# A change to a kernel

A Trainium2 kernel in raw Bass. Each change is traced through the code before it is run; then its result is given, and at the end why.

## The kernel

This version passes the check below.

~~~python
from contextlib import ExitStack
import concourse.bass as bass
from concourse import mybir
F32 = mybir.dt.float32
F32R = mybir.dt.float32r
F16 = mybir.dt.float16
I32 = mybir.dt.int32
ALU = mybir.AluOpType
ACT = mybir.ActivationFunctionType
P = 128
HOT_TABLE = 1000
HOT_ROWS = 8
MAX_HOT = 8
DVE, SCALAR = 0, 1
def dlrm_tower(nc, dense, ids, tables, w1, b1, w2, b2, w3, y):
    B, D = dense.shape
    NF = len(tables)
    FEATS = NF + 1
    PAIRS = FEATS * NF // 2
    H1, H2 = w2.shape
    TILES = B // P
    UNITS = TILES // 2
    UNIT = 2 * P
    assert D == P and w1.shape[0] == 2 * D + PAIRS and TILES == 2 * UNITS and UNITS % 2 == 0
    HOT = []
    for f in reversed(range(NF - 1)):
        if len(HOT) < MAX_HOT and f + 1 not in HOT[:1] and tables[f].shape[0] == tables[f + 1].shape[0] == HOT_TABLE:
            HOT = [f, f + 1] + HOT
    COLD = [f for f in range(NF) if f not in HOT]
    NH, NC = len(HOT), len(COLD)
    HOT_P = HOT_TABLE // HOT_ROWS
    HOT_RUNS = NH // 2
    STAGES = 5
    assert NH % 2 == 0 and HOT_P <= P
    turned_features = [0] + [f + 1 for f in COLD]
    slot_of = {f: n for n, f in enumerate(turned_features)}
    cold = []
    for f in turned_features:
        if cold and len(cold[-1]) < 4 and cold[-1][-1] == f - 1:
            cold[-1].append(f)
        else:
            cold.append([f])
    COLD_RUNS = [cold, cold[:-1] + [cold[-1][:1], cold[-1][1:]] if HOT_RUNS % 2 else cold]
    NCOLD = [len(runs) for runs in COLD_RUNS]
    TURNS = sum(NCOLD)
    FIRST = (NCOLD[0] + 1) // 2
    GATHERS = [[f - 1 for run in cold[:FIRST] for f in run if f], [f - 1 for run in cold[FIRST:] for f in run]]
    assert len(cold[-1]) > 1 and (TURNS + HOT_RUNS) % 2 == 0
    SPAN = [slice(fields[0], fields[-1] + 1) for fields in GATHERS]
    PIECES = 8
    CUT = 5
    spaced = [[] for _ in range(PIECES)]
    for n in range(HOT_RUNS):
        spaced[n * PIECES // HOT_RUNS].append(("hot", n))
    for n in range(NCOLD[0]):
        spaced[n].append(("cold", n))
    eager = [[("hot", n) for n in range(HOT_RUNS)] + [("cold", 0)]] + [[("cold", n)] for n in range(1, NCOLD[0])]
    eager += [[]] * (PIECES - len(eager))
    second = [[("cold", n)] if n < NCOLD[1] else [] for n in range(PIECES)]
    assert NCOLD[1] <= PIECES
    def engine_of(kind, run):
        return DVE if kind == "cold" and run % 3 == 0 else SCALAR
    def number(first_unit):
        out, made = {}, [0, 0]
        for slot, plan in enumerate([eager if first_unit else spaced, second]):
            for piece in plan:
                for kind, run in piece:
                    who = engine_of(kind, run)
                    out[slot, kind, run] = (len(out) % 2, who, made[who])
                    made[who] += 1
        return out, made
    NUMBERED = {first: number(first)[0] for first in (True, False)}
    COPIES = number(False)[1]
    def is_first(u):
        return isinstance(u, int) and u == 0
    def plan_of(u, slot):
        return second if slot else eager if is_first(u) else spaced
    ROWS = 32
    GROUP = P // ROWS
    IN_BANK = 4
    GRAMS = 4
    COLS = FEATS - 1
    WIDE = GROUP * COLS
    Q = -(-COLS // GROUP)
    PQ = -(-PAIRS // P)
    K1 = PQ + 1
    M1, M2 = H1 // P, H2 // P
    HUSES = M1 + M2
    assert GRAMS * 2 * IN_BANK * GROUP == P and ROWS >= FEATS and IN_BANK * WIDE <= 512
    with ExitStack() as ctx:
        def sb(name, shape, dt=F32):
            return ctx.enter_context(nc.sbuf_tensor(name, shape, dt))
        def ps(name, shape, dt=F32):
            return ctx.enter_context(nc.psum_tensor(name, shape, dt))
        def sem(name):
            return ctx.enter_context(nc.semaphore(name))
        idx = sb("idx", [P, TILES + 2, NF], I32)
        idx_slot = sb("idx_slot", [P, 2, NF], I32)
        emb = sb("emb", [P, 2, NC + 1, D])
        ident = sb("ident", [P, P])
        xT = sb("xT", [P, 2, P, ROWS])
        denseT = [sb(f"denseT{i}", [P, UNIT]) for i in range(2)]
        held = sb("held", [P, NH, P])
        hot = sb("hot", [HOT_P, NH, 2, HOT_ROWS, D], F32R)
        onehot = [sb(f"onehot{i}", [HOT_P, HOT_ROWS, UNIT], F32R) for i in range(2)]
        row_of = sb("row_of", [HOT_P, HOT_ROWS])
        hot_idx = sb("hot_idx", [P, TILES, NH])
        hot_idxT = sb("hot_idxT", [P, B], F16)
        pick = sb("pick", [P, NH, P], F16)
        with nc.sbuf_tensor("stage", [HOT_P, STAGES, HOT_ROWS * D], F32) as stage:
            pass
        z = [sb(f"z{i}", [P, Q, UNIT]) for i in range(2)]
        z_pack = sb("z_pack", [P, PQ, UNIT])
        z_high = sb("z_high", [P, K1, UNIT], F32R)
        z_low = sb("z_low", [P, K1, UNIT], F32R)
        with nc.sbuf_tensor("wz", [P, K1, H1], F32) as wz:
            pass
        wz_low = sb("wz_low", [P, K1, H1], F32R)
        wz_high = sb("wz_high", [P, K1, H1], F32R)
        with nc.sbuf_tensor("w2s", [P, M1, H2], F32) as w2s:
            pass
        w2_low = sb("w2_low", [P, M1, H2], F32R)
        w2_high = sb("w2_high", [P, M1, H2], F32R)
        w3s = sb("w3s", [P, M2])
        b1s = sb("b1s", [P, M1])
        b2s = sb("b2s", [P, M2])
        with nc.sbuf_tensor("wd2", [P, H1], F32) as wd2, nc.sbuf_tensor("ones", [P, P], F32) as ones:
            pass
        h1_high = sb("h1_high", [P, M1, UNIT], F32R)
        h1_low = sb("h1_low", [P, M1, UNIT], F32R)
        h1 = sb("h1", [P, 2, UNIT])
        h2 = sb("h2", [P, M2, UNIT])
        y_sb = sb("y_sb", [P, TILES])
        t_ps = [ps(f"t_ps{i}", [P, 4, P]) for i in range(2)]
        g_ps = [ps(f"g_ps{i}", [P, 2, 512]) for i in range(2)]
        h_ps = ps("h_ps", [P, 512])
        s_ps = ps("s_ps", [P, 2, UNIT])
        idx_landed = sem("idx_landed")
        dense_landed = [sem(f"dense_landed{s}") for s in range(2)]
        gathered = [[sem(f"gathered{s}_{part}") for part in range(2)] for s in range(2)]
        table_landed = [sem(f"table_landed{s}") for s in range(STAGES)]
        wd_landed = sem("wd_landed")
        bias_landed = sem("bias_landed")
        ones_set = sem("ones_set")
        ident_ready = sem("ident_ready")
        rows_numbered = sem("rows_numbered")
        idx_pad_zero = sem("idx_pad_zero")
        pads_zero = sem("pads_zero")
        hot_idxT_zero = sem("hot_idxT_zero")
        wz_zero = sem("wz_zero")
        wd_summed = sem("wd_summed")
        weights_high = sem("weights_high")
        weights_cut = sem("weights_cut")
        hot_idx_ready = sem("hot_idx_ready")
        hot_idx_turned = sem("hot_idx_turned")
        hot_idxT_ready = sem("hot_idxT_ready")
        pick_ready = sem("pick_ready")
        table_high = sem("table_high")
        table_cut = sem("table_cut")
        idx_copied = sem("idx_copied")
        parts_begun = sem("parts_begun")
        loads_begun = sem("loads_begun")
        turned = sem("turned")
        spread = sem("spread")
        onehot_ready = sem("onehot_ready")
        looked_up = sem("looked_up")
        copied = [sem("copied_dve"), sem("copied_act")]
        held_moved = sem("held_moved")
        dense_high = sem("dense_high")
        dense_cut = sem("dense_cut")
        gram_done = sem("gram_done")
        z_dve = sem("z_dve")
        z_act = sem("z_act")
        z_packed = sem("z_packed")
        z_high_cut = sem("z_high_cut")
        z_cut = sem("z_cut")
        h_done = sem("h_done")
        h_ready = sem("h_ready")
        h_low_cut = sem("h_low_cut")
        y_done = sem("y_done")
        y_copied = sem("y_copied")
        y_stored = sem("y_stored")
        block = ctx.enter_context(nc.Block())
        dense_tiles = dense.rearrange("(p t) d -> p t d", t=TILES)
        PACK, row = [], 0
        for f in range(COLS):
            r0 = row
            while r0 < row + COLS - f:
                r1 = min(row + COLS - f, (r0 // P + 1) * P)
                PACK.append((r0 // P, r0 % P, r0 % P + r1 - r0, f, f + 1 + r0 - row))
                r0 = r1
            row += COLS - f
        @block.sync
        def _(sp):
            sp.dma_start(idx[:, 0:TILES, :], ids.rearrange("(p t) f -> p t f", t=TILES)).then_inc(idx_landed, 16)
            def load_dense(t, slot):
                sp.dma_start(emb[:, slot, 0, :], dense_tiles[:, bass.ds(t, 1), :].rearrange("p o d -> p (o d)")
                             ).then_inc(dense_landed[slot], 16)
            def load_next_dense(u, slot):
                sp.wait_ge(turned, TURNS * u + NCOLD[0] * slot + 1)
                sp.sem_inc(loads_begun, 1)
                load_dense(2 * u + 2 + slot, slot)
            def pack(u, parity):
                sp.wait_ge(z_dve, 2 * GRAMS * (u + 1))
                sp.sem_inc(loads_begun, 1)
                sp.wait_ge(z_act, 2 * GRAMS * (u + 1))
                sp.sem_inc(loads_begun, 1)
                if not is_first(u):
                    sp.wait_ge(z_cut, u)
                    sp.sem_inc(loads_begun, 1)
                for chunk, r0, r1, f, g in PACK:
                    part = ROWS * (f % GROUP) + g
                    sp.dma_start(z_pack[r0:r1, chunk, :], z[parity][part:part + r1 - r0, f // GROUP, :]
                                 ).then_inc(z_packed, 16)
            for h, f in enumerate(HOT):
                if h >= STAGES:
                    sp.wait_ge(table_cut, h - STAGES + 1)
                sp.dma_start(stage[:, h % STAGES, :], tables[f].rearrange("(p k) d -> p (k d)", k=HOT_ROWS)
                             ).then_inc(table_landed[h % STAGES], 16)
                if h == 1:
                    for slot in range(2):
                        load_dense(slot, slot)
            load_next_dense(0, 0)
            load_next_dense(0, 1)
            load_next_dense(1, 0)
            sp.wait_ge(pads_zero, 1)
            pack(0, 0)
            load_next_dense(1, 1)
            with sp.Fori(1, UNITS // 2 - 1) as v:
                for parity in range(2):
                    load_next_dense(2 * v + parity, 0)
                    pack(2 * v + parity - 1, 1 - parity)
                    load_next_dense(2 * v + parity, 1)
            load_next_dense(UNITS - 2, 0)
            pack(UNITS - 3, 1)
            load_next_dense(UNITS - 2, 1)
            pack(UNITS - 2, 0)
            pack(UNITS - 1, 1)
            sp.wait_ge(y_copied, UNITS + 1)
            sp.dma_start(y.rearrange("(p t) o -> p (t o)", t=TILES), y_sb[:]).then_inc(y_stored, 16)
            sp.wait_ge(y_stored, 16)
        @block.gpsimd
        def _(pool):
            pool.memset(ones[:], 1.0).then_inc(ones_set, 1)
            pool.wait_ge(ones_set, 1)
            pool.affine_select(out=ident[:], in_=ones[:], compare_op=ALU.is_equal, fill=0.0, base=0,
                               pattern=[[-1, P]], channel_multiplier=1).then_inc(ident_ready, 1)
            pool.iota(row_of[:], [[1, HOT_ROWS]], base=0, channel_multiplier=HOT_ROWS,
                      allow_small_or_imprecise_dtypes=True).then_inc(rows_numbered, 1)
            with pool.Fori(0, UNITS) as u:
                for slot in range(2):
                    for part in range(2):
                        pool.wait_ge(idx_copied, 4 * u + 2 * slot + part + 1)
                        pool.sem_inc(parts_begun, 1)
                        for f in GATHERS[part]:
                            pool.indirect_dma_start(
                                emb[:, slot, slot_of[f + 1], :], None, tables[f][:, :],
                                bass.IndirectOffsetOnAxis(ap=idx_slot[:, slot, f:f + 1], axis=0)
                            ).then_inc(gathered[slot][part], 16)
        @block.tensor
        def _(pe):
            def spread_indices(u, c):
                if not (is_first(u) and c == 0):
                    pe.wait_ge(onehot_ready, NH * u + 2 * c)
                for n in range(2):
                    last = pe.matmul(s_ps[:, n, :], pick[:, 2 * c + n, :], hot_idxT[:, bass.ds(UNIT * u, UNIT)],
                                     start=True, stop=True)
                last.then_inc(spread, 1)
            def look_up(u, c, bank):
                for n in range(2):
                    h = 2 * c + n
                    if is_first(u):
                        pe.wait_ge(table_cut, h + 1)
                    pe.wait_ge(onehot_ready, NH * u + h + 1)
                    if n == 1 and c + 1 < HOT_RUNS:
                        spread_indices(u, c + 1)
                    out = t_ps[bank][:, 2 * n:2 * n + 2, :].rearrange("d a s -> d (a s)")
                    for part in (1, 0):
                        for k in range(HOT_ROWS):
                            last = pe.matmul(out, hot[:, h, part, k, :], onehot[n][:, k, :],
                                             start=(part == 1 and k == 0), stop=(part == 0 and k == HOT_ROWS - 1))
                    last.then_inc(looked_up, 1)
            def turn(u, slot, run, bank):
                if run == 0:
                    pe.wait_ge(dense_landed[slot], 16 * (u + 1))
                if run in (0, FIRST):
                    part = run // FIRST
                    pe.wait_ge(gathered[slot][part], 16 * len(GATHERS[part]) * (u + 1))
                for n, f in enumerate(COLD_RUNS[slot][run]):
                    last = pe.transpose(t_ps[bank][:, n, :], emb[:, slot, slot_of[f], :], ident[:])
                last.then_inc(turned, 1)
            def fill(u, slot, kind, run):
                bank, _, _ = NUMBERED[is_first(u)][slot, kind, run]
                before = [k for k in NUMBERED[is_first(u)] if NUMBERED[is_first(u)][k][0] == bank]
                at = before.index((slot, kind, run))
                if at:
                    _, who, n = NUMBERED[is_first(u)][before[at - 1]]
                    pe.wait_ge(copied[who], COPIES[who] * u + n + 1)
                elif not is_first(u):
                    was = is_first(u - 1) if isinstance(u, int) else False
                    last = [k for k in NUMBERED[was] if NUMBERED[was][k][0] == bank][-1]
                    _, who, n = NUMBERED[was][last]
                    pe.wait_ge(copied[who], COPIES[who] * (u - 1) + n + 1)
                if kind == "hot":
                    look_up(u, run, bank)
                else:
                    turn(u, slot, run, bank)
            def gram(u, slot, i):
                m = 2 * GRAMS * u + GRAMS * slot + i // 2
                if i == 0:
                    for who in (DVE, SCALAR):
                        n = 1 + max(v[2] for k, v in NUMBERED[False].items() if k[0] <= slot and v[1] == who)
                        pe.wait_ge(copied[who], COPIES[who] * u + n)
                    if slot:
                        pe.wait_ge(held_moved, u + 1)
                if i % 2 == 0 and not (is_first(u) and slot == 0 and i < 4):
                    pe.wait_ge(z_dve, m - 1)
                    pe.wait_ge(z_act, m - 1)
                x = xT[:, slot]
                for n in range(IN_BANK):
                    s0 = GROUP * (IN_BANK * i + n)
                    last = pe.matmul(g_ps[i // 2 % 2][0:P - ROWS + FEATS, i % 2, n * WIDE:(n + 1) * WIDE],
                                     x[:, s0:s0 + GROUP, :].rearrange("d s f -> d (s f)")[:, 0:P - ROWS + FEATS],
                                     x[:, s0:s0 + GROUP, 0:COLS], start=True, stop=True)
                if i % 2 == 1:
                    last.then_inc(gram_done, 1)
            def in_parts(out, w_high, w_low, x_high, x_low, start, stop):
                pe.matmul(out, w_low, x_high, start=start, stop=False)
                pe.matmul(out, w_high, x_low, start=False, stop=False)
                return pe.matmul(out, w_high, x_high, start=False, stop=stop)
            def layers(u, i):
                out = h_ps[:, 0:UNIT]
                if i < M1:
                    if i == 0:
                        pe.wait_ge(y_copied, u + 1)
                        pe.wait_ge(z_cut, u + 1)
                        pe.wait_ge(dense_cut, u + 1)
                    else:
                        pe.wait_ge(h_ready, HUSES * u + i)
                    cols = slice(P * i, P * (i + 1))
                    for q in range(K1):
                        last = in_parts(out, wz_high[:, q, cols], wz_low[:, q, cols], z_high[:, q, :],
                                        z_low[:, q, :], q == 0, q == K1 - 1)
                    last.then_inc(h_done, 1)
                elif i < HUSES:
                    cols = slice(P * (i - M1), P * (i - M1 + 1))
                    pe.wait_ge(h_ready, HUSES * u + i)
                    if i == M1:
                        pe.wait_ge(h_low_cut, M1 * (u + 1) + 2)
                    for k in range(M1):
                        last = in_parts(out, w2_high[:, k, cols], w2_low[:, k, cols], h1_high[:, k, :],
                                        h1_low[:, k, :], k == 0, k == M1 - 1)
                    last.then_inc(h_done, 1)
                elif i == HUSES:
                    pe.wait_ge(h_ready, HUSES * (u + 1))
                    for tile in range(2):
                        for c in range(M2):
                            last = pe.matmul(h_ps[:, tile:tile + 1], h2[:, c, P * tile:P * (tile + 1)],
                                             w3s[:, c:c + 1], start=(c == 0), stop=(c == M2 - 1))
                    last.then_inc(y_done, 1)
            def step(u, slot, new=True, grams=True, done=True, ahead=True):
                for i in range(PIECES):
                    if new:
                        for kind, run in plan_of(u, slot)[i]:
                            fill(u, slot, kind, run)
                    if grams:
                        gram(u if slot else u - 1, 1 - slot, i)
                    if new and ahead and slot and i == 0:
                        spread_indices(u + 1, 0)
                    if slot and done:
                        layers(u - 2, i)
            pe.wait_ge(ident_ready, 1)
            pe.wait_ge(hot_idx_ready, 1)
            for t in range(TILES):
                c = t // 4
                last = pe.transpose(g_ps[c // 2][0:NH, c % 2, P * (t % 4):P * (t % 4 + 1)], hot_idx[:, t, :],
                                    ident[:])
            last.then_inc(hot_idx_turned, 1)
            pe.wait_ge(hot_idxT_ready, 1)
            pe.wait_ge(pick_ready, 1)
            spread_indices(0, 0)
            step(0, 0, grams=False)
            pe.wait_ge(pads_zero, 1)
            step(0, 1, done=False)
            step(1, 0)
            step(1, 1, done=False)
            pe.wait_ge(weights_cut, 2)
            pe.wait_ge(bias_landed, 64)
            with pe.Fori(2, UNITS - 1) as u:
                step(u, 0)
                step(u, 1)
            step(UNITS - 1, 0)
            step(UNITS - 1, 1, ahead=False)
            step(UNITS, 0, new=False)
            step(UNITS, 1, new=False, grams=False)
            step(UNITS + 1, 1, new=False, grams=False)
        def copy_bank(engine, copy, u, parity, slot, kind, run):
            bank, who, _ = NUMBERED[is_first(u)][slot, kind, run]
            if kind == "cold":
                engine.wait_ge(turned, TURNS * u + NCOLD[0] * slot + run + 1)
                runs = COLD_RUNS[slot][run]
                if run == 0:
                    if slot == 0 and not (isinstance(u, int) and u < 2):
                        engine.wait_ge(dense_cut, u - 1)
                    copy(denseT[parity][:, P * slot:P * (slot + 1)], t_ps[bank][:, 0, :])
                copy(xT[:, slot, :, runs[0]:runs[-1] + 1].rearrange("d s f -> d f s"),
                     t_ps[bank][:, 0:len(runs), :]).then_inc(copied[who], 1)
            else:
                engine.wait_ge(looked_up, NH * u + 2 * run + 2)
                f0, f1 = HOT[2 * run] + 1, HOT[2 * run + 1] + 1
                both = t_ps[bank][:].rearrange("d (h a) s -> d h a s", h=2)
                copy(xT[:, 0, :, f0:f1 + 1:f1 - f0].rearrange("d s f -> d f s"), both[:, :, 0, :])
                copy(held[:, 2 * run:2 * run + 2, :], both[:, :, 1, :]).then_inc(copied[who], 1)
        def copy_pairs(engine, copy, u, parity, slot, m, members, done):
            if slot == 0 and m == 0 and not (isinstance(u, int) and u < 2):
                engine.wait_ge(z_packed, 16 * len(PACK) * (u - 1))
            engine.wait_ge(gram_done, 2 * GRAMS * u + GRAMS * slot + m + 1)
            g = g_ps[m % 2][:, :, 0:IN_BANK * WIDE].rearrange("r e (n s c) -> r e n s c", n=IN_BANK, s=GROUP)
            size = 2 * GROUP * IN_BANK
            s0 = P * slot + size * m
            zz = z[parity][:, :, s0:s0 + size].rearrange("r q (e n s) -> r s e n q", e=2, s=GROUP)
            for s in members:
                for j in range(GROUP):
                    nq = -(-(COLS - j) // GROUP)
                    last = copy(zz[ROWS * j:ROWS * j + FEATS, s, :, :, 0:nq],
                                g[ROWS * s:ROWS * s + FEATS, :, :, s, j:j + GROUP * (nq - 1) + 1:GROUP])
            last.then_inc(done, 1)
        @block.vector
        def _(dve):
            dve.memset(idx[:, TILES:, :], 0).then_inc(idx_pad_zero, 1)
            dve.wait_ge(idx_landed, 16)
            for slot in range(2):
                for part in range(2):
                    dve.tensor_copy(idx_slot[:, slot, SPAN[part]], idx[:, slot, SPAN[part]]).then_inc(idx_copied, 1)
            for h, f in enumerate(HOT):
                last = dve.tensor_copy(hot_idx[:, :, h], idx[:, 0:TILES, f])
            last.then_inc(hot_idx_ready, 1)
            dve.memset(hot_idxT[:], 0.0).then_inc(hot_idxT_zero, 1)
            dve.wait_ge(ident_ready, 1)
            for h in range(NH):
                last = dve.tensor_copy(pick[:, h, :], ident[:, h:h + 1].to_broadcast([P, P]))
            last.then_inc(pick_ready, 1)
            dve.memset(wz[:, PQ - 1, :], 0.0).then_inc(wz_zero, 1)
            dve.sem_inc(h_low_cut, 2)
            def one_hot(u, h):
                dve.wait_ge(spread, HOT_RUNS * u + h // 2 + 1)
                if not (is_first(u) and h < 2):
                    dve.wait_ge(looked_up, NH * u + h - 1)
                here = s_ps[0:HOT_P, h % 2, :].unsqueeze(1).to_broadcast([HOT_P, HOT_ROWS, UNIT])
                rows = row_of[:].unsqueeze(2).to_broadcast([HOT_P, HOT_ROWS, UNIT])
                dve.tensor_tensor(onehot[h % 2][:], here, rows, ALU.is_equal).then_inc(onehot_ready, 1)
            def cut_table(h):
                dve.wait_ge(table_high, h + 1)
                part = hot[:, h].rearrange("p a k d -> p a (k d)")
                dve.tensor_tensor(part[:, 1, :], stage[:, h % STAGES, :], part[:, 0, :].bitcast(F32),
                                  ALU.subtract).then_inc(table_cut, 1)
            def cut_dense(u, parity):
                dve.wait_ge(dense_high, u + 1)
                dve.tensor_tensor(z_low[:, PQ, :], denseT[parity][:], z_high[:, PQ, :].bitcast(F32),
                                  ALU.subtract).then_inc(dense_cut, 1)
            def cut_z(u):
                dve.wait_ge(z_high_cut, u + 1)
                dve.tensor_tensor(z_low[:, 0:PQ, :], z_pack[:], z_high[:, 0:PQ, :].bitcast(F32),
                                  ALU.subtract).then_inc(z_cut, 1)
            def step(u, parity, slot, new=True, grams=True, done=True, ahead=True):
                if slot == 0 and done:
                    cut_dense(u - 2, parity)
                for i in range(PIECES):
                    if new:
                        for kind, run in plan_of(u, slot)[i]:
                            if kind == "hot" and run + 1 < HOT_RUNS:
                                one_hot(u, 2 * run + 2)
                                if is_first(u):
                                    one_hot(u, 2 * run + 3)
                        if i and slot == 0 and not is_first(u):
                            for kind, run in plan_of(u, slot)[i - 1]:
                                if kind == "hot" and run + 1 < HOT_RUNS:
                                    one_hot(u, 2 * run + 3)
                        for kind, run in plan_of(u, slot)[i]:
                            if engine_of(kind, run) == DVE:
                                copy_bank(dve, dve.tensor_copy, u, parity, slot, kind, run)
                    if grams and i % 2 == 1:
                        copy_pairs(dve, dve.tensor_copy, u if slot else u - 1, parity if slot else 1 - parity, 1 - slot,
                                   i // 2, (0, 1), z_dve)
                    if new and i in (FIRST - 1, NCOLD[slot] - 1):
                        part = int(i >= FIRST)
                        dve.wait_ge(turned, TURNS * u + NCOLD[0] * slot + i + 1)
                        dve.tensor_copy(idx_slot[:, slot, SPAN[part]], idx[:, bass.ds(2 * u + slot + 2, 1), SPAN[part]]
                                        .rearrange("p o f -> p (o f)")).then_inc(idx_copied, 1)
                    if slot == 0 and done and i == CUT:
                        cut_z(u - 2)
                    if slot and done and i < M1:
                        dve.wait_ge(h_ready, HUSES * (u - 2) + i + 1)
                        dve.tensor_tensor(h1_low[:, i, :], h1[:, i % 2, :], h1_high[:, i, :].bitcast(F32),
                                          ALU.subtract).then_inc(h_low_cut, 1)
                    if new and ahead and slot and i in (2, 4):
                        one_hot(u + 1, i // 2 - 1)
            dve.wait_ge(rows_numbered, 1)
            cut_table(0)
            one_hot(0, 0)
            cut_table(1)
            one_hot(0, 1)
            for h in range(2, NH):
                cut_table(h)
            dve.wait_ge(idx_pad_zero, 1)
            dve.memset(xT[:, :, :, FEATS:ROWS], 0.0)
            dve.wait_ge(table_cut, NH)
            dve.memset(z_pack[:, PQ - 1, :], 0.0).then_inc(pads_zero, 1)
            step(0, 0, 0, grams=False, done=False)
            dve.wait_ge(pads_zero, 1)
            step(0, 0, 1, done=False)
            dve.wait_ge(wd_landed, 64)
            dve.tensor_tensor(wz[:, PQ, :], wz[:, PQ, :], wd2[:], ALU.add).then_inc(wd_summed, 1)
            step(1, 1, 0, done=False)
            dve.wait_ge(weights_high, 2)
            dve.tensor_tensor(wz_low[:], wz[:], wz_high[:].bitcast(F32), ALU.subtract).then_inc(weights_cut, 1)
            dve.tensor_tensor(w2_low[:], w2s[:], w2_high[:].bitcast(F32), ALU.subtract).then_inc(weights_cut, 1)
            step(1, 1, 1, done=False)
            with dve.Fori(1, UNITS // 2 - 1) as v:
                for parity in range(2):
                    step(2 * v + parity, parity, 0)
                    step(2 * v + parity, parity, 1)
            step(UNITS - 2, 0, 0)
            step(UNITS - 2, 0, 1)
            step(UNITS - 1, 1, 0)
            step(UNITS - 1, 1, 1, ahead=False)
            step(UNITS, 0, 0, new=False)
            step(UNITS, 0, 1, new=False, grams=False)
            step(UNITS + 1, 1, 0, new=False, grams=False)
            step(UNITS + 1, 1, 1, new=False, grams=False)
        @block.scalar
        def _(act):
            act.dma_start(w2s[:], w2.rearrange("(m p) n -> p m n", p=P)).then_inc(bias_landed, 16)
            with nc.allow_non_contiguous_dma(reason="a few hundred words, once"):
                act.dma_start(b1s[:], b1.rearrange("(m p) -> p m", p=P)).then_inc(bias_landed, 16)
                act.dma_start(b2s[:], b2.rearrange("(m p) -> p m", p=P)).then_inc(bias_landed, 16)
                act.dma_start(w3s[:], w3.rearrange("(m p) o -> p (m o)", p=P)).then_inc(bias_landed, 16)
            act.sem_inc(y_copied, 1)
            def table_part(h):
                act.wait_ge(table_landed[h % STAGES], 16 * (h // STAGES + 1))
                act.copy(hot[:, h, 0].rearrange("p k d -> p (k d)"), stage[:, h % STAGES, :]).then_inc(table_high, 1)
            act.wait_ge(hot_idxT_zero, 1)
            act.wait_ge(hot_idx_turned, 1)
            for c in range(4):
                last = act.copy(hot_idxT[0:NH, 512 * c:512 * (c + 1)], g_ps[c // 2][0:NH, c % 2, :])
            last.then_inc(hot_idxT_ready, 1)
            for h in range(NH):
                table_part(h)
            act.dma_start(wd2[:], w1[D + PAIRS:2 * D + PAIRS, :]).then_inc(wd_landed, 16)
            act.dma_start(wz[:, PQ, :], w1[0:D, :]).then_inc(wd_landed, 16)
            act.dma_start(wz[:, 0:PQ - 1, :], w1[D:D + (PQ - 1) * P, :].rearrange("(q p) n -> p q n", p=P)).then_inc(wd_landed, 16)
            act.wait_ge(wz_zero, 1)
            act.dma_start(wz[0:PAIRS - (PQ - 1) * P, PQ - 1, :], w1[D + (PQ - 1) * P:D + PAIRS, :]).then_inc(wd_landed, 16)
            def cut_dense(u, parity):
                act.wait_ge(copied[DVE], COPIES[DVE] * u + NUMBERED[False][1, "cold", 0][2] + 1)
                act.copy(z_high[:, PQ, :], denseT[parity][:]).then_inc(dense_high, 1)
            def cut_z(u):
                act.wait_ge(z_packed, 16 * len(PACK) * (u + 1))
                act.copy(z_high[:, 0:PQ, :], z_pack[:]).then_inc(z_high_cut, 1)
            def move_held(u):
                act.wait_ge(copied[SCALAR], COPIES[SCALAR] * u + 1 + max(
                    v[2] for k, v in NUMBERED[is_first(u)].items() if k[1] == "hot"))
                h = 0
                while h < NH:
                    n = 1
                    while h + n < NH and HOT[h + n] == HOT[h] + n:
                        n += 1
                    f0 = HOT[h] + 1
                    last = act.copy(xT[:, 1, :, f0:f0 + n].rearrange("d s f -> d f s"), held[:, h:h + n, :])
                    h += n
                last.then_inc(held_moved, 1)
            def layers(u, i):
                if i < HUSES:
                    act.wait_ge(h_done, HUSES * u + i + 1)
                    if i < M1:
                        act.wait_ge(h_low_cut, M1 * u + i + 1)
                        act.activation(h1_high[:, i, :], h_ps[:, 0:UNIT], ACT.Relu, bias=b1s[:, i:i + 1])
                        act.activation(h1[:, i % 2, :], h_ps[:, 0:UNIT], ACT.Relu,
                                       bias=b1s[:, i:i + 1]).then_inc(h_ready, 1)
                    else:
                        act.activation(h2[:, i - M1, :], h_ps[:, 0:UNIT], ACT.Relu,
                                       bias=b2s[:, i - M1:i - M1 + 1]).then_inc(h_ready, 1)
                elif i == HUSES:
                    act.wait_ge(y_done, u + 1)
                    act.copy(y_sb[:, bass.ds(2 * u, 2)], h_ps[:, 0:2]).then_inc(y_copied, 1)
            def step(u, parity, slot, new=True, grams=True, done=True):
                if slot == 0 and done:
                    cut_dense(u - 2, parity)
                if slot and new:
                    move_held(u)
                for i in range(PIECES):
                    if new:
                        for kind, run in plan_of(u, slot)[i]:
                            if engine_of(kind, run) == SCALAR:
                                copy_bank(act, act.copy, u, parity, slot, kind, run)
                    if grams and i % 2 == 1:
                        copy_pairs(act, act.copy, u if slot else u - 1, parity if slot else 1 - parity, 1 - slot,
                                   i // 2, (2, 3), z_act)
                    if slot == 0 and done and i == CUT:
                        cut_z(u - 2)
                    if slot and done:
                        layers(u - 2, i)
            step(0, 0, 0, grams=False, done=False)
            act.wait_ge(pads_zero, 1)
            step(0, 0, 1, done=False)
            step(1, 1, 0, done=False)
            act.wait_ge(wd_summed, 1)
            act.copy(wz_high[:], wz[:]).then_inc(weights_high, 1)
            act.wait_ge(bias_landed, 64)
            act.copy(w2_high[:], w2s[:]).then_inc(weights_high, 1)
            step(1, 1, 1, done=False)
            with act.Fori(1, UNITS // 2 - 1) as v:
                for parity in range(2):
                    step(2 * v + parity, parity, 0)
                    step(2 * v + parity, parity, 1)
            step(UNITS - 2, 0, 0)
            step(UNITS - 2, 0, 1)
            step(UNITS - 1, 1, 0)
            step(UNITS - 1, 1, 1)
            step(UNITS, 0, 0, new=False)
            step(UNITS, 0, 1, new=False, grams=False)
            step(UNITS + 1, 1, 0, new=False, grams=False)
            step(UNITS + 1, 1, 1, new=False, grams=False)
def kernel(**inputs):
    import numpy as _np
    import concourse.bacc as _bacc
    from concourse import mybir as _mybir
    from concourse.bass_utils import run_bass_kernel_spmd as _run
    nc = _bacc.Bacc("TRN2", target_bir_lowering=False, num_devices=1)
    arrays, aps = {}, {}
    for name, value in inputs.items():
        a = _np.ascontiguousarray(value)
        arrays[f"in_{name}"] = a
        aps[name] = nc.dram_tensor(f"in_{name}", a.shape, _mybir.dt.from_np(a.dtype), kind="ExternalInput").ap()
    n_tables = aps["ids"].shape[1]
    y = nc.dram_tensor("out_y", (aps["ids"].shape[0], 1), _mybir.dt.float32, kind="ExternalOutput").ap()
    dlrm_tower(nc, aps["r_dense_features"], aps["ids"], [aps[f"tbl_{f}"] for f in range(n_tables)],
               aps["W_top1"], aps["b_top1"], aps["W_top2"], aps["b_top2"], aps["W_top3"], y)
    r = _run(nc, [arrays], core_ids=[0])
    return r.results[0]["out_y"]
~~~

## The check

Each version is built for the chip and then run in the instruction-level simulator with its race detector on. The run must end, and the outputs must be finite and agree with the reference within bounds. A version can fail by a data race, a semaphore race, a deadlock, NaN or inf, wrong values, a read of memory that it has not written, or a refusal by the build. The simulator fills memory that was never written with NaN and refuses most reads of bytes that still belong to an earlier tile.

## Change 1, to the kernel above

~~~diff
--- before.py
+++ after.py
@@ -54,12 +54,14 @@
         spaced[n * PIECES // HOT_RUNS].append(("hot", n))
     for n in range(NCOLD[0]):
         spaced[n].append(("cold", n))
-    eager = [[("hot", n) for n in range(HOT_RUNS)] + [("cold", 0)]] + [[("cold", n)] for n in range(1, NCOLD[0])]
-    eager += [[]] * (PIECES - len(eager))
+    eager = [[("cold", n)] if n < NCOLD[0] else [] for n in range(PIECES)]
+    eager[0] = [("hot", n) for n in range(HOT_RUNS // 2)] + eager[0]
+    for n in range(HOT_RUNS // 2, HOT_RUNS):
+        eager[FIRST + n - HOT_RUNS // 2].append(("hot", n))
     second = [[("cold", n)] if n < NCOLD[1] else [] for n in range(PIECES)]
     assert NCOLD[1] <= PIECES
     def engine_of(kind, run):
-        return DVE if kind == "cold" and run % 3 == 0 else SCALAR
+        return DVE if kind == "cold" and run == 0 else SCALAR
     def number(first_unit):
         out, made = {}, [0, 0]
         for slot, plan in enumerate([eager if first_unit else spaced, second]):
@@ -159,7 +161,7 @@
         table_cut = sem("table_cut")
         idx_copied = sem("idx_copied")
         parts_begun = sem("parts_begun")
-        loads_begun = sem("loads_begun")
+        sp_waited = sem("sp_waited")
         turned = sem("turned")
         spread = sem("spread")
         onehot_ready = sem("onehot_ready")
@@ -190,6 +192,9 @@
                 PACK.append((r0 // P, r0 % P, r0 % P + r1 - r0, f, f + 1 + r0 - row))
                 r0 = r1
             row += COLS - f
+        last_pack = emb[:, 0, 0:2 * PQ, :].rearrange("p (q t) d -> p q (t d)", q=PQ)
+        def layer_bank(i, two_banks):
+            return s_ps[:, 0, :] if two_banks and i % 2 else h_ps[:, 0:UNIT]
         @block.sync
         def _(sp):
             sp.dma_start(idx[:, 0:TILES, :], ids.rearrange("(p t) f -> p t f", t=TILES)).then_inc(idx_landed, 16)
@@ -198,19 +203,19 @@
                              ).then_inc(dense_landed[slot], 16)
             def load_next_dense(u, slot):
                 sp.wait_ge(turned, TURNS * u + NCOLD[0] * slot + 1)
-                sp.sem_inc(loads_begun, 1)
+                sp.sem_inc(sp_waited, 1)
                 load_dense(2 * u + 2 + slot, slot)
-            def pack(u, parity):
+            def pack(u, parity, out):
                 sp.wait_ge(z_dve, 2 * GRAMS * (u + 1))
-                sp.sem_inc(loads_begun, 1)
+                sp.sem_inc(sp_waited, 1)
                 sp.wait_ge(z_act, 2 * GRAMS * (u + 1))
-                sp.sem_inc(loads_begun, 1)
-                if not is_first(u):
+                sp.sem_inc(sp_waited, 1)
+                if out is z_pack and not is_first(u):
                     sp.wait_ge(z_cut, u)
-                    sp.sem_inc(loads_begun, 1)
+                    sp.sem_inc(sp_waited, 1)
                 for chunk, r0, r1, f, g in PACK:
                     part = ROWS * (f % GROUP) + g
-                    sp.dma_start(z_pack[r0:r1, chunk, :], z[parity][part:part + r1 - r0, f // GROUP, :]
+                    sp.dma_start(out[r0:r1, chunk, :], z[parity][part:part + r1 - r0, f // GROUP, :]
                                  ).then_inc(z_packed, 16)
             for h, f in enumerate(HOT):
                 if h >= STAGES:
@@ -224,18 +229,18 @@
             load_next_dense(0, 1)
             load_next_dense(1, 0)
             sp.wait_ge(pads_zero, 1)
-            pack(0, 0)
+            pack(0, 0, z_pack)
             load_next_dense(1, 1)
             with sp.Fori(1, UNITS // 2 - 1) as v:
                 for parity in range(2):
                     load_next_dense(2 * v + parity, 0)
-                    pack(2 * v + parity - 1, 1 - parity)
+                    pack(2 * v + parity - 1, 1 - parity, z_pack)
                     load_next_dense(2 * v + parity, 1)
             load_next_dense(UNITS - 2, 0)
-            pack(UNITS - 3, 1)
+            pack(UNITS - 3, 1, z_pack)
             load_next_dense(UNITS - 2, 1)
-            pack(UNITS - 2, 0)
-            pack(UNITS - 1, 1)
+            pack(UNITS - 2, 0, z_pack)
+            pack(UNITS - 1, 1, last_pack)
             sp.wait_ge(y_copied, UNITS + 1)
             sp.dma_start(y.rearrange("(p t) o -> p (t o)", t=TILES), y_sb[:]).then_inc(y_stored, 16)
             sp.wait_ge(y_stored, 16)
@@ -328,23 +333,25 @@
                 pe.matmul(out, w_low, x_high, start=start, stop=False)
                 pe.matmul(out, w_high, x_low, start=False, stop=False)
                 return pe.matmul(out, w_high, x_high, start=False, stop=stop)
-            def layers(u, i):
-                out = h_ps[:, 0:UNIT]
+            def layers(u, i, two_banks=False):
+                out = layer_bank(i, two_banks)
+                if i == 0:
+                    pe.wait_ge(y_copied, u + 1)
+                    pe.wait_ge(z_cut, u + 1)
+                    pe.wait_ge(dense_cut, u + 1)
+                elif not two_banks or i in (M1, HUSES):
+                    pe.wait_ge(h_ready, HUSES * u + i)
+                elif i > 1:
+                    pe.wait_ge(h_ready, HUSES * u + i - 1)
                 if i < M1:
-                    if i == 0:
-                        pe.wait_ge(y_copied, u + 1)
-                        pe.wait_ge(z_cut, u + 1)
-                        pe.wait_ge(dense_cut, u + 1)
-                    else:
-                        pe.wait_ge(h_ready, HUSES * u + i)
                     cols = slice(P * i, P * (i + 1))
                     for q in range(K1):
-                        last = in_parts(out, wz_high[:, q, cols], wz_low[:, q, cols], z_high[:, q, :],
-                                        z_low[:, q, :], q == 0, q == K1 - 1)
+                        rows = PAIRS - P * q if q == PQ - 1 else P
+                        last = in_parts(out, wz_high[0:rows, q, cols], wz_low[0:rows, q, cols],
+                                        z_high[0:rows, q, :], z_low[0:rows, q, :], q == 0, q == K1 - 1)
                     last.then_inc(h_done, 1)
                 elif i < HUSES:
                     cols = slice(P * (i - M1), P * (i - M1 + 1))
-                    pe.wait_ge(h_ready, HUSES * u + i)
                     if i == M1:
                         pe.wait_ge(h_low_cut, M1 * (u + 1) + 2)
                     for k in range(M1):
@@ -352,7 +359,6 @@
                                         h1_low[:, k, :], k == 0, k == M1 - 1)
                     last.then_inc(h_done, 1)
                 elif i == HUSES:
-                    pe.wait_ge(h_ready, HUSES * (u + 1))
                     for tile in range(2):
                         for c in range(M2):
                             last = pe.matmul(h_ps[:, tile:tile + 1], h2[:, c, P * tile:P * (tile + 1)],
@@ -390,10 +396,11 @@
                 step(u, 0)
                 step(u, 1)
             step(UNITS - 1, 0)
-            step(UNITS - 1, 1, ahead=False)
+            step(UNITS - 1, 1, done=False, ahead=False)
             step(UNITS, 0, new=False)
-            step(UNITS, 1, new=False, grams=False)
-            step(UNITS + 1, 1, new=False, grams=False)
+            for u in range(UNITS - 3, UNITS):
+                for i in range(HUSES + 1):
+                    layers(u, i, two_banks=True)
         def copy_bank(engine, copy, u, parity, slot, kind, run):
             bank, who, _ = NUMBERED[is_first(u)][slot, kind, run]
             if kind == "cold":
@@ -442,6 +449,7 @@
             last.then_inc(pick_ready, 1)
             dve.memset(wz[:, PQ - 1, :], 0.0).then_inc(wz_zero, 1)
             dve.sem_inc(h_low_cut, 2)
+            dve.memset(xT[:, :, :, FEATS:ROWS], 0.0)
             def one_hot(u, h):
                 dve.wait_ge(spread, HOT_RUNS * u + h // 2 + 1)
                 if not (is_first(u) and h < 2):
@@ -458,10 +466,14 @@
                 dve.wait_ge(dense_high, u + 1)
                 dve.tensor_tensor(z_low[:, PQ, :], denseT[parity][:], z_high[:, PQ, :].bitcast(F32),
                                   ALU.subtract).then_inc(dense_cut, 1)
-            def cut_z(u):
+            def cut_z(u, packed):
                 dve.wait_ge(z_high_cut, u + 1)
-                dve.tensor_tensor(z_low[:, 0:PQ, :], z_pack[:], z_high[:, 0:PQ, :].bitcast(F32),
+                dve.tensor_tensor(z_low[:, 0:PQ, :], packed, z_high[:, 0:PQ, :].bitcast(F32),
                                   ALU.subtract).then_inc(z_cut, 1)
+            def cut_h(u, i):
+                dve.wait_ge(h_ready, HUSES * u + i + 1)
+                dve.tensor_tensor(h1_low[:, i, :], h1[:, i % 2, :], h1_high[:, i, :].bitcast(F32),
+                                  ALU.subtract).then_inc(h_low_cut, 1)
             def step(u, parity, slot, new=True, grams=True, done=True, ahead=True):
                 if slot == 0 and done:
                     cut_dense(u - 2, parity)
@@ -472,6 +484,8 @@
                                 one_hot(u, 2 * run + 2)
                                 if is_first(u):
                                     one_hot(u, 2 * run + 3)
+                                    for h in range(2 * run + 4, min(2 * run + 6, NH)):
+                                        cut_table(h)
                         if i and slot == 0 and not is_first(u):
                             for kind, run in plan_of(u, slot)[i - 1]:
                                 if kind == "hot" and run + 1 < HOT_RUNS:
@@ -481,18 +495,16 @@
                                 copy_bank(dve, dve.tensor_copy, u, parity, slot, kind, run)
                     if grams and i % 2 == 1:
                         copy_pairs(dve, dve.tensor_copy, u if slot else u - 1, parity if slot else 1 - parity, 1 - slot,
-                                   i // 2, (0, 1), z_dve)
+                                   i // 2, (0,), z_dve)
                     if new and i in (FIRST - 1, NCOLD[slot] - 1):
                         part = int(i >= FIRST)
                         dve.wait_ge(turned, TURNS * u + NCOLD[0] * slot + i + 1)
                         dve.tensor_copy(idx_slot[:, slot, SPAN[part]], idx[:, bass.ds(2 * u + slot + 2, 1), SPAN[part]]
                                         .rearrange("p o f -> p (o f)")).then_inc(idx_copied, 1)
                     if slot == 0 and done and i == CUT:
-                        cut_z(u - 2)
+                        cut_z(u - 2, z_pack[:])
                     if slot and done and i < M1:
-                        dve.wait_ge(h_ready, HUSES * (u - 2) + i + 1)
-                        dve.tensor_tensor(h1_low[:, i, :], h1[:, i % 2, :], h1_high[:, i, :].bitcast(F32),
-                                          ALU.subtract).then_inc(h_low_cut, 1)
+                        cut_h(u - 2, i)
                     if new and ahead and slot and i in (2, 4):
                         one_hot(u + 1, i // 2 - 1)
             dve.wait_ge(rows_numbered, 1)
@@ -500,13 +512,12 @@
             one_hot(0, 0)
             cut_table(1)
             one_hot(0, 1)
-            for h in range(2, NH):
-                cut_table(h)
+            cut_table(2)
+            cut_table(3)
             dve.wait_ge(idx_pad_zero, 1)
-            dve.memset(xT[:, :, :, FEATS:ROWS], 0.0)
+            step(0, 0, 0, grams=False, done=False)
             dve.wait_ge(table_cut, NH)
             dve.memset(z_pack[:, PQ - 1, :], 0.0).then_inc(pads_zero, 1)
-            step(0, 0, 0, grams=False, done=False)
             dve.wait_ge(pads_zero, 1)
             step(0, 0, 1, done=False)
             dve.wait_ge(wd_landed, 64)
@@ -523,11 +534,18 @@
             step(UNITS - 2, 0, 0)
             step(UNITS - 2, 0, 1)
             step(UNITS - 1, 1, 0)
-            step(UNITS - 1, 1, 1, ahead=False)
-            step(UNITS, 0, 0, new=False)
-            step(UNITS, 0, 1, new=False, grams=False)
-            step(UNITS + 1, 1, 0, new=False, grams=False)
-            step(UNITS + 1, 1, 1, new=False, grams=False)
+            step(UNITS - 1, 1, 1, done=False, ahead=False)
+            step(UNITS, 0, 0, new=False, done=False)
+            for i in range(M1):
+                cut_h(UNITS - 3, i)
+            cut_dense(UNITS - 2, 0)
+            cut_z(UNITS - 2, z_pack[:])
+            for i in range(M1):
+                cut_h(UNITS - 2, i)
+            cut_dense(UNITS - 1, 1)
+            cut_z(UNITS - 1, last_pack)
+            for i in range(M1):
+                cut_h(UNITS - 1, i)
         @block.scalar
         def _(act):
             act.dma_start(w2s[:], w2.rearrange("(m p) n -> p m n", p=P)).then_inc(bias_landed, 16)
@@ -539,6 +557,8 @@
             def table_part(h):
                 act.wait_ge(table_landed[h % STAGES], 16 * (h // STAGES + 1))
                 act.copy(hot[:, h, 0].rearrange("p k d -> p (k d)"), stage[:, h % STAGES, :]).then_inc(table_high, 1)
+            act.wait_ge(ident_ready, 1)
+            act.copy(y_sb[:], ident[:, 0:TILES])
             act.wait_ge(hot_idxT_zero, 1)
             act.wait_ge(hot_idx_turned, 1)
             for c in range(4):
@@ -554,9 +574,9 @@
             def cut_dense(u, parity):
                 act.wait_ge(copied[DVE], COPIES[DVE] * u + NUMBERED[False][1, "cold", 0][2] + 1)
                 act.copy(z_high[:, PQ, :], denseT[parity][:]).then_inc(dense_high, 1)
-            def cut_z(u):
+            def cut_z(u, packed):
                 act.wait_ge(z_packed, 16 * len(PACK) * (u + 1))
-                act.copy(z_high[:, 0:PQ, :], z_pack[:]).then_inc(z_high_cut, 1)
+                act.copy(z_high[:, 0:PQ, :], packed).then_inc(z_high_cut, 1)
             def move_held(u):
                 act.wait_ge(copied[SCALAR], COPIES[SCALAR] * u + 1 + max(
                     v[2] for k, v in NUMBERED[is_first(u)].items() if k[1] == "hot"))
@@ -569,16 +589,17 @@
                     last = act.copy(xT[:, 1, :, f0:f0 + n].rearrange("d s f -> d f s"), held[:, h:h + n, :])
                     h += n
                 last.then_inc(held_moved, 1)
-            def layers(u, i):
+            def layers(u, i, two_banks=False):
+                out = layer_bank(i, two_banks)
                 if i < HUSES:
                     act.wait_ge(h_done, HUSES * u + i + 1)
                     if i < M1:
                         act.wait_ge(h_low_cut, M1 * u + i + 1)
-                        act.activation(h1_high[:, i, :], h_ps[:, 0:UNIT], ACT.Relu, bias=b1s[:, i:i + 1])
-                        act.activation(h1[:, i % 2, :], h_ps[:, 0:UNIT], ACT.Relu,
+                        act.activation(h1_high[:, i, :], out, ACT.Relu, bias=b1s[:, i:i + 1])
+                        act.activation(h1[:, i % 2, :], out, ACT.Relu,
                                        bias=b1s[:, i:i + 1]).then_inc(h_ready, 1)
                     else:
-                        act.activation(h2[:, i - M1, :], h_ps[:, 0:UNIT], ACT.Relu,
+                        act.activation(h2[:, i - M1, :], out, ACT.Relu,
                                        bias=b2s[:, i - M1:i - M1 + 1]).then_inc(h_ready, 1)
                 elif i == HUSES:
                     act.wait_ge(y_done, u + 1)
@@ -595,9 +616,9 @@
                                 copy_bank(act, act.copy, u, parity, slot, kind, run)
                     if grams and i % 2 == 1:
                         copy_pairs(act, act.copy, u if slot else u - 1, parity if slot else 1 - parity, 1 - slot,
-                                   i // 2, (2, 3), z_act)
+                                   i // 2, (1, 2, 3), z_act)
                     if slot == 0 and done and i == CUT:
-                        cut_z(u - 2)
+                        cut_z(u - 2, z_pack[:])
                     if slot and done:
                         layers(u - 2, i)
             step(0, 0, 0, grams=False, done=False)
@@ -616,11 +637,22 @@
             step(UNITS - 2, 0, 0)
             step(UNITS - 2, 0, 1)
             step(UNITS - 1, 1, 0)
-            step(UNITS - 1, 1, 1)
-            step(UNITS, 0, 0, new=False)
-            step(UNITS, 0, 1, new=False, grams=False)
-            step(UNITS + 1, 1, 0, new=False, grams=False)
-            step(UNITS + 1, 1, 1, new=False, grams=False)
+            step(UNITS - 1, 1, 1, done=False)
+            step(UNITS, 0, 0, new=False, done=False)
+            for i in range(M1):
+                layers(UNITS - 3, i, two_banks=True)
+            cut_dense(UNITS - 2, 0)
+            cut_z(UNITS - 2, z_pack[:])
+            for i in range(M1, HUSES + 1):
+                layers(UNITS - 3, i, two_banks=True)
+            for i in range(M1):
+                layers(UNITS - 2, i, two_banks=True)
+            cut_dense(UNITS - 1, 1)
+            for i in range(M1, HUSES + 1):
+                layers(UNITS - 2, i, two_banks=True)
+            cut_z(UNITS - 1, last_pack)
+            for i in range(HUSES + 1):
+                layers(UNITS - 1, i, two_banks=True)
 def kernel(**inputs):
     import numpy as _np
     import concourse.bacc as _bacc
~~~

### Trace

1. Hunks in order.
- `eager` is rebuilt: half the hot runs go in piece 0 and the rest follow cold runs from piece `FIRST`. `engine_of` gives DVE only cold run 0.
- `loads_begun` becomes `sp_waited`.
- New `last_pack` is a view of `emb[:, 0, 0:2*PQ, :]`. New `layer_bank` selects `h_ps` or `s_ps[:, 0, :]`.
- `pack` takes `out`, and its `z_cut` wait holds only for `z_pack`. The last pack writes `last_pack`.
- PE `layers` gets two banks, and chunk `PQ-1` contracts only `PAIRS - P*q` rows. The PE tail runs three layer groups after all grams.
- DVE: the `xT` pad memset moves up, `cut_table` moves into the first step, `copy_pairs` takes member 0 only, and the tail is rewritten.
- ACT: a dummy copy into `y_sb`, `copy_pairs` members 1..3, and a rewritten tail.

2. Sizes. The four 512-wide copies into `hot_idxT` give B = 2048, TILES = 16, UNITS = 8. NF is not printed. With 26 tables, FEATS = 27, PAIRS = 351, PQ = 3, K1 = 4. M1 = 4 and M2 = 2 are assumed, with NH = 8 and HOT_RUNS = 4. N stands for `len(PACK)`.

3. Does the new first-unit plan deadlock? DVE does cuts 0..3 and one-hots 0 and 1. At hot 0 it does one-hots 2 and 3, then cuts 4 and 5. At hot 1 it does one-hots 4 and 5, then cuts 6 and 7. ACT runs all eight `table_part` first, and those need loads 5..7, which need `table_cut` 1..3; DVE has issued those before any step. One-hot 6 waits `spread` >= 4. PE issues that in `look_up(0, 2)` after `onehot_ready` >= 6 and `table_cut` >= 6, both given earlier in DVE's stream. The cold run before it on PE waits only for ACT copies and gathers. The cycle does not close.

4. Is `stage` overwritten early by `z`, `z_pack` or `z_high`, which follow its released space? `step(0,0,0, grams=False)` writes no `z`. DVE then waits `table_cut` >= NH before `memset(z_pack...)`, which gives `pads_zero`. ACT, PE and SP each wait `pads_zero` before their first use of the results. The aliasing stays ordered.

5. The `xT` pads are zeroed earlier on DVE, still before the `pads_zero` increment that PE waits for. `y_sb` receives `ident` after `ident_ready`, and every column is rewritten on ACT before the `y_copied` wait for 9.

6. `copy_pairs` split: DVE reads PSUM partitions 0..26, ACT 32..58, 64..90 and 96..122. The quadrants differ. The Trainium skill's PSUM page states that different quadrants of a bank may be accessed together, so there is no collision.

7. Shortened contraction: chunk 2 uses 95 rows of both operands. `last_pack` rows 95..127 of chunk 2 hold old gathered rows; those are written, finite, and not contracted. `emb` slot 0 is free once the unit 7 slot 0 transposes finish. `pack(7)` waits `z_dve` and `z_act` >= 64, which follow the grams, which follow the copies of those transposes. The view's bytes are therefore safe.

8. Two-bank layers: i = 1 uses `s_ps`, whose last one-hot read was confirmed by `onehot_ready` in `look_up(7, 3)`. i = 2 waits `h_ready` 6u+1 (bank `h_ps` read), i = 3 waits 6u+2, i = 4 waits 6u+4, i = 5 waits 6u+4 (layer 3 read), i = 6 waits 6u+6. Each overwrite has its reader counted.

9. Tail order: ACT does layers(5, 0..3), cut_dense 6, cut_z 6, layers(5, 4..6), layers(6, 0..3), cut_dense 7, layers(6, 4..6), cut_z 7, layers 7. DVE does the matching cuts. Writes of `z_high` come after `h_done` of layer 3 of the previous unit. No cycle appears.

10. The removed wait in `pack(7)`: what else did `sp.wait_ge(z_cut, u)` order? All packs increment one semaphore, `z_packed`. With the wait, pack(u) started only after cut_z(u-1), and ACT's part of that had waited `z_packed >= 16 * N * u`. All increments of earlier packs had thus arrived before pack(u) could add its own. Now `pack(7, last_pack)` waits only `z_dve >= 64` and `z_act >= 64`.

11. Does any path to those values include completion of pack 6? ACT before `z_act` 64: `step(7, 1, 1, done=False)` and `step(8, 0, 0, new=False, done=False)`. The only `z_packed` wait there is in `copy_pairs(7, slot 0, m 0)`, for 16*N*6, which covers packs 0..5. `cut_z(5)`, in `step(7,1,0)`, also waits 16*N*6. The wait for 16*N*7 is in `cut_z(UNITS - 2, z_pack[:])`, which now comes after `step(8,0,0)` and after layers(5, 0..3). DVE passes through no wait for it either: its `cut_z(6)` is also moved behind. PE grams wait for `copied`, `held_moved`, `z_dve` and `z_act` only. SP issues pack 6 and never waits for `z_packed`.

12. Could the queue itself order the two packs? Both are issued on SP. The Trainium skill's DMA page says completion is not FIFO per issuing engine and warns that two DMAs in flight on one semaphore can let a wait pass before the earlier has landed. So with pack 6 at 16*N - 1 and pack 7 adding 1, ACT's wait for 16*N*7 is met while `z_pack` is incomplete. Pack 6 is normally issued a whole step earlier, so values may well be right in time. The ordering is still absent, and by then pack 7 really is issued while ACT still has layers 5 ahead of that wait.

13. Is a different pair similarly exposed? Packs 1..6 keep the `z_cut` wait, and `table_landed`, `dense_landed` and `gathered` are split by stage, slot or part. Only the last pack breaks the discipline.

14. Weighing: plan, banks, aliasing and operands hold. The finding is the `z_packed` wait for 7 packs, which increments of pack 7 can help meet. The forecast is a semaphore race reported at ACT's `cut_z(UNITS - 2)`; the resulting unordered read of `z_pack` is its consequence. The doubt is whether the detector treats same-queue DMAs as ordered.

Verdict before the run: it fails with a semaphore race (chance of passing: 20 in 100).

### Result

The version deadlocked.

~~~text
DeadlockException: Deadlock detected!
simulate(): machine quiescent with 7 timeline(s) still parked — deadlock:
  Core 0: PE waits for ACT, ACT waits for PE.
  The program has branches, so an instruction said to be still to come may never run.
  Core 0: PE is stuck at I-1561 (RegisterAlu, just before kernel.py:285): h_ready (Sem149) is 6 and must be >= 7. ACT I-3352 (Activation, kernel.py:599) adds 1 on each pass of its loop, and ACT is stuck in that loop at I-3477; 35 more instructions would add to it.
  Core 0: ACT is stuck at I-3477 (TensorCopy, kernel.py:419): looked_up (Sem136) is 24 and must be >= 26. PE I-1096 (Matmult, kernel.py:285) adds 1 on each pass of its loop, and PE is stuck in that loop at I-1561; 15 more instructions would add to it.
  Core 0: DVE is stuck at I-2551 (RegisterAlu, just before kernel.py:459): spread (Sem134) is 13 and must be >= 14. PE I-1108 (Matmult, kernel.py:271) adds 1 on each pass of its loop, and PE is stuck in that loop at I-1561; 6 more instructions would add to it.
  Core 0: PL is stuck at I-373 (EventSemaphore, just before kernel.py:261): idx_copied (Sem130) is 16 and must be >= 17. DVE I-2398 (TensorCopy, kernel.py:502) adds 1 on each pass of its loop, and DVE is stuck in that loop at I-2551; 15 more instructions would add to it.
  Core 0: SP is stuck at I-189 (EventSemaphore, just before kernel.py:202): turned (Sem133) is 30 and must be >= 31. PE I-1138 (Matmult, kernel.py:295) adds 1 on each pass of its loop, and PE is stuck in that loop at I-1561; 19 more instructions would add to it.
~~~

## Trying a fix

PE's line reads `h_ready` 6, needed 7. HUSES = 6, so that is `HUSES * u + i` for u = 0, i = 7. `step` calls `layers` for all eight PIECES; before the change i = 7 did nothing. Now `elif not two_banks or i in (M1, HUSES)` makes PE wait for unit 1's first activation, whose matmuls come a unit later in PE's own stream. ACT therefore lacks `looked_up` 26, DVE `spread` 14, SP `turned` 31 and Pool `idx_copied` 17. A repair must end `layers` past HUSES; a return at its top covers both modes. Step 10's slip stands behind it: `pack(7)` may add to `z_packed` while pack 6 is still landing, so SP must first wait for all seven earlier packs.

~~~diff
--- before.py
+++ after.py
@@ -214,4 +214,7 @@
                     sp.wait_ge(z_cut, u)
                     sp.sem_inc(sp_waited, 1)
+                if out is not z_pack:
+                    sp.wait_ge(z_packed, 16 * len(PACK) * u)
+                    sp.sem_inc(sp_waited, 1)
                 for chunk, r0, r1, f, g in PACK:
                     part = ROWS * (f % GROUP) + g
@@ -335,4 +338,6 @@
                 return pe.matmul(out, w_high, x_high, start=False, stop=stop)
             def layers(u, i, two_banks=False):
+                if i > HUSES:
+                    return
                 out = layer_bank(i, two_banks)
                 if i == 0:
~~~

With the return, piece 7 again asks nothing of PE, and waits for i = 0 to 6 stay as they are. The new SP wait counts only packs 0 to 6, all issued before it, so it adds no cycle, and pack 7's increments follow every counted one. The remaining risk is the tail, which the deadlock kept from running: its two banks, `last_pack` over `emb`, and the order of the cuts. A recount of those finds no missing wait, so passing is likely. Chance of passing: 85 in 100.

The patched version passed the check.

The run confirms that the build ends with right values and no reported race; the patched version was not run on a chip. The early return cures the deadlock. It empties only the `layers` call of piece 7; the `gram` call of that piece still has PE work, so the sentence that piece 7 asks nothing of PE was too wide. The SP wait for `z_packed` was not tested alone, so its need rests on the code. It gives up any overlap of pack 7 with pack 6; a semaphore for the last pack alone, waited on in `cut_z(UNITS - 1, last_pack)`, would keep that.

## Why change 1 failed

A wait whose only increment depends on instructions behind it in the same engine's stream cannot end; that follows from the code. Before the change, `if i < M1`, `elif i < HUSES` and `elif i == HUSES` bounded every `h_ready` wait. A chip would hang too, since PE's stream holds the same wait (not run).

For `z_packed`, an increment that a wait did not count is safe only when ordered after the wait or after the increments it counted. The `z_cut` wait gave that order before.

The trace in hindsight. No step visited `layers` inside the steady loop. Step 8 checked only the `two_banks=True` tail, where the caller bounds i with `range(HUSES + 1)`. The other caller, `for i in range(PIECES)`, goes one index further with `two_banks=False`. Step 1 listed the hunk as "PE `layers` gets two banks" and missed that the waits had left their guards. Step 9's "No cycle appears" covered the tail alone, and step 14's sentence that plan and banks hold skipped PE's steady loop, whose first trip (u = 2) is where the hang comes.

Steps 10 to 12 named a second fault by reading: nothing orders pack 7's increments of `z_packed` after those of pack 6. The failing run stopped before that point, so no run reported it. The Trainium skill's DMA page supports the hazard, and the patched version does not have it, because SP waits for the earlier packs before it issues the last one.

To carry over. When a change lifts a wait out of guarded branches, run it for every index each caller passes, including indices for which the old body did nothing, and check that the increment it needs does not depend on later instructions of the same engine.
